# A change to a kernel

A Trainium2 kernel in raw Bass. Each change is traced through the code before it is run; then its result is given, and at the end why.

## The inputs

From the reference program:

~~~python
kernel_name = 'mk_gnn_resnorm_d4_gnn_r8_260f5a'
~~~

The reference program's inputs, by name, type and shape:

~~~text
x: float32 [1250, 512]
src: int32 [21250]
dst: int32 [21250]
edge_attr_4: float32 [21250, 4]
edge_attr_8: float32 [21250, 8]
L0_gnn_W_gat: float32 [512, 512]
L0_gnn_att_src: float32 [8, 64]
L0_gnn_att_dst: float32 [8, 64]
L0_gnn_gat_bias: float32 [512]
L0_gnn_bn_gamma: float32 [512]
L0_gnn_bn_beta: float32 [512]
L0_gnn_W_skip: float32 [512, 512]
L0_gnn_b_skip: float32 [512]
L1_gnn_W_up0: float32 [128, 128]
L1_gnn_W_up1: float32 [128, 128]
L1_gnn_W_mlp1: float32 [8, 64]
L1_gnn_W_mlp2: float32 [64, 64]
L1_gnn_W_mlp3: float32 [64, 64]
L1_gnn_W_mlp4: float32 [64, 512]
L1_gnn_W_out0: float32 [256, 128]
L1_gnn_W_out1: float32 [256, 128]
L2_gnn_W: float32 [512, 512]
L2_gnn_a: float32 [1024, 1]
L2_gnn_base_w: float32 [512, 512]
L2_gnn_spline_w: float32 [512, 512, 8]
L3_gnn_w: float32 [512, 1024]
~~~

## The kernel

This version passes the check below. Parts that the changes do not touch are left out, as marked.

~~~python
import numpy as np
import concourse.bass as bass
from concourse import mybir
from contextlib import ExitStack
N, D, E = 1250, 512, 21250
H, C = 8, 64
MUL, HID = 128, 64
NP, NB = 125, 10
KT = D // 128
EC = E // NP
GT = 4
GS = GT * 128
G = (E + NB * (GS - 1)) // GS
G += G % 2
RW = 16
R_DL, R_SRCF, R_SRCI, R_Y, R_F = 0, 1, 2, 4, 8
NEG = -1.0e30
SLOPE = 0.2
EPS = 1e-5
# ... lines 20 to 25 stand in the diff
SILU2 = 1.679177
WR = 5
DB = 32
NDB = -(-N // DB)
TP = 2 * GT
NT = G * GT
LEAD = 2
HALF = N // 2 + 1
SPAN = 2 * HALF
NBK = 2 * NB
NPAIR = NT // 2
WP = 4
SKIP0 = 3
NQ = 4
NDG = G // 2
DGB = 4
NSM = 17
AHEAD = 3
assert NB % WR == 0 and G % 4 == 0
HB = NB // 2
assert E + NDB * 127 <= NT * 128 and G % 4 == 0
assert NP * NB == N and NP * EC == E and ROUNDS * SB == EC and ROUNDS % 2 == 1
class Chain:
    def __init__(self, eng, sem):
        self.eng, self.sem, self.n, self.i, self.per, self.at = eng, sem, 0, None, 0, 0
    def link(self, ins):
        ins.then_inc(self.sem, 1)
        self.at += 1
        if self.i is None:
            self.n, self.at = self.n + self.at, 0
            self.eng.wait_ge(self.sem, self.n)
        else:
            self.eng.wait_ge(self.sem, self.i * self.per + (self.n + self.at))
    def trail(self, ins):
        ins.then_inc(self.sem, 1)
        self.at += 1
        self.eng.wait_ge(self.sem, (0 if self.i is None else self.i * self.per) + (self.n + self.at - 1))
    def enter(self, i, per):
        self.i, self.per, self.at = i, per, 0
    def leave(self, times):
        assert self.at == self.per, (self.at, self.per)
        self.n += times * self.per
        self.i, self.at = None, 0
def build(nc, a, out):
    f32, i32, u32 = mybir.dt.float32, mybir.dt.int32, mybir.dt.uint32
    f32r = mybir.dt.float32r
    bf16, f16, u16 = mybir.dt.bfloat16, mybir.dt.float16, mybir.dt.uint16
    ALU = mybir.AluOpType
    ACT = mybir.ActivationFunctionType
    X = mybir.AxisListType.X
    ctx = ExitStack()
    with ctx:
        def sb(name, shape, dt=f32):
            return ctx.enter_context(nc.sbuf_tensor(name, shape, dt))
        def dram(name, shape, dt=f32):
            return nc.dram_tensor(name, shape, dt, kind="Internal").ap()
        def sem(name):
            return ctx.enter_context(nc.semaphore(name))
        recs = dram("recs", (128 * NT, RW))
        as_rows = dram("as_rows", (2 * H, N))
        uv_rows = dram("uv_rows", (2 * H, N))
        den_rows = dram("den_rows", (H, N))
        rec_rows = dram("rec_rows", (H, N))
        h3_rows = dram("h3_rows", (G // 2, 128, GS))
        xup = dram("xup", (N, D))
        x_sb = sb("x_sb", [NP, NB, D])
        cnt_d = sb("cnt_d", [NP, NB * SPAN], u16)
# ... lines 93 to 105 left out
        iota_src = sb("iota_src", [128, N], f16)
        iota_dst = sb("iota_dst", [128, NP], f32)
        gblk = sb("gblk", [1, NPAIR // WP], i32)
        w32, gcol_k = sb("w32", [NBK, WP]), sb("gcol_k", [NBK, 1])
        epsc = sb("epsc", [128, 1])
        mv = sb("mv", [NP, NB, 2])
        bst = sb("bst", [NP, NB, 6])
        rstd = sb("rstd", [NP, NB])
        deg = sb("deg", [NP, NB])
        ARENA = 29550
        arena = sb("arena", [128, ARENA])
        def at(off, shape, dt=f32):
            size = int(np.prod(shape[1:]))
            words = size if dt in (f32, f32r, i32, u32) else (size + 1) // 2
            assert off + words <= ARENA
            v = arena[:shape[0], off:off + words]
            if dt != f32:
                v = v.bitcast(dt)
            if len(shape) == 3:
                v = v.rearrange("p (a b) -> p a b", a=shape[1])
            if len(shape) == 4:
                v = v.rearrange("p (a b c) -> p a b c", a=shape[1], b=shape[2])
            return v
        PS = ctx.enter_context(nc.psum_tensor("PS", [128, 8, 512], f32))
        o = [0]
        def nxt(shape, dt=f32):
            v = at(o[0], shape, dt)
            o[0] += int(np.prod(shape[1:]))
            return v
        srci, dsti = nxt([NP, EC], i32), nxt([NP, EC], i32)
        dstf, blk, posf = (nxt([NP, EC]) for _ in range(3))
        pos = nxt([NP, EC], u32)
        o[0] += 2 * NB * EC
        a4, a8, rec = nxt([NP, EC, 4]), nxt([NP, EC, 8]), nxt([NP, EC, RW])
        EMP = NT // 4
        tot, base = nxt([NP, NBK]), nxt([NP, NBK])
        ngi, ngf, gend, gbase = nxt([128, NBK], i32), nxt([128, NBK]), nxt([128, NBK]), nxt([128, NBK])
        ind_k = nxt([NBK, NPAIR])
        empty = nxt([128, EMP, RW])
        assert o[0] <= 12000
        b_rows = at(12000, [128, D])
        xT = at(13000, [128, KT, N])
        w_gat, w_skip = at(18000, [128, KT, D]), at(20048, [128, KT, D])
        att_d = at(22096, [128, KT, 2 * H])
        wgT = at(26000, [128, KT, D])
        h_sb = at(23120, [NP, NB, D])
        wa = sb("wa", [128, KT, 32])
        rows4 = cnt_s[:, 2:4, :].rearrange("p a n -> p (a n)").bitcast(f32)
        blk_i, dl_i = at(12520, [NP, EC], i32), at(12790, [NP, EC], i32)
        blk_e = at(12700, [NP, EC], f16)
        mask_e = cnt_s[:].rearrange("p b n -> p (b n)")[:, 0:NDB * EC].rearrange("p (b e) -> p b e", b=NDB)
        cum_e = cnt_d[:, 0:NDB * EC].bitcast(f16).rearrange("p (b e) -> p b e", b=NDB)
        val_e = at(1020, [NP, NDB, EC], u16)
        mask_k, cum_k, val_k = at(1020, [NP, NBK, EC], u16), at(2720, [NP, NBK, EC], f16), at(4420, [NP, NBK, EC], u16)
        id_k, half_k = blk_e, posf
        sc = sb("sc", [NP, NB, 2 * H])
        rows16 = cnt_s[0:2 * H, 0:2, :].rearrange("p a n -> p (a n)").bitcast(f32)
        mx1 = sb("mx1", [NP, NB])
        mxh = sb("mxh", [NP, H, NB])
        uv = sb("uv", [NP, NB, 2 * H])
        c8 = sb("c8", [NP, 2, NB])
        c2 = sb("c2", [NP, 2, NB])
        sc8 = sb("sc8", [NP, H, NB])
        sc2 = sb("sc2", [NP, H, NB])
        rden = sb("rden", [NP, NB])
        tile_i, lane_i = dsti, blk.bitcast(i32)
# ... lines 172 to 178 stand in the diff
        tile_oh = cnt_s[:].rearrange("p b n -> p (b n)")[:, 4 * N:4 * N + SBUFS * PR * 2 * NT].bitcast(f16)\
            .rearrange("p (a c t) -> p a c t", a=SBUFS * PR, t=2)
        srt_s, srt_d = sb("srt_s", [128, NT]), sb("srt_d", [128, NT], f16)
        oh_src = at(1020, [128, 2 * WP, 640], bf16)
        oh_dst = at(11000, [128, 2 * WP, 2 * NP], bf16).rearrange("p a (c t) -> p a c t", t=2)
        cnt_f = at(1020, [NP, 2, N])
        rec_sb = at(9300, [128, NDG, 2 * GT * RW])
        cnt_ev = at(28300, [NP, 3, HALF], u16)
        nomask = at(13000, [NP, NB, N], bf16)
        as_b = at(2000, [NP, 2, N])
        junk = at(4600, [NP, 2, N], bf16)
        uvrow_sb = at(28300, [2 * H, N])
        UV = at(0, [NP, 2, 2, N])
        wt = at(5000, [NP, WR, N])
        OT = at(13000, [128, KT, N])
        hs = at(19300, [NP, NB, 3 * C])
        rrow = at(21400, [128, N])
        drow = at(28300, [128, N])
        dcol = sb("dcol", [NP, 2, NB])
        rcol = sb("rcol", [NP, 2, NB])
        fT = at(5900, [128, 2, GS])
        hid1, hid2, hid3 = at(19300, [128, 4, GS]), at(21348, [128, 3, GS]), at(7600, [128, 3, GS])
        w_m1, w_m2, w_m3 = sb("w_m1", [128, 128]), sb("w_m2", [128, 128]), sb("w_m3", [128, 128])
        bnp = sb("bnp", [128, 3, KT])
        bst1 = sb("bst1", [128, KT, 5, 6])
        mv1 = sb("mv1", [128, KT, 2])
        scl1 = sb("scl1", [128, KT])
        shf1 = sb("shf1", [128, KT])
        acc = at(0, [128, NDB * 256])
        ring = at(10240, [128, 2 * GT, D])
        xT1 = at(14336, [128, KT, N])
        xup_st = at(19500, [NP, 2, D])
        prod = at(14336, [128, 4, 8 * MUL])
        sel4 = at(18944, [128, 4, 4 * DB])
        eq4 = at(19500, [128, 2, 4 * DB])
        h3 = at(23530, [128, 2, GS])
        w_up0, w_up1 = at(25504, [128, MUL]), at(25632, [128, MUL])
        w_m4 = at(25952, [128, 4 * MUL])
        w_o0, w_o1 = at(26464, [128, 2, MUL]), at(26720, [128, 2, MUL])
        msgT = at(10240, [128, 8, NDB * DB])
        gidx = sb("gidx", [128, 2, TP], u32)
        gslot = sb("gslot", [128, 2, TP * RW])
        P50 = at(0, [NP, NB, N])
        UV2 = at(12500, [NP, 2, N])
        t2, e2 = at(15000, [NP, 2, N]), at(17500, [NP, 2, N])
        wa2 = sb("wa2", [128, KT, 32])
        rows4b = at(0, [128, N])
        w_l2a, w_l2b = at(0, [128, 3, D]), at(7000, [128, D])
        w2T = at(9300, [128, KT, D])
        expw = sb("expw", [1, 1])
        a2r, a2 = sb("a2r", [2 * KT, 128]), sb("a2", [128, 2, KT])
        xT2 = at(20480, [128, KT, N])
        st_b = at(10800, [NP, N])
        nomask2 = at(12100, [NP, NB, N], bf16)
        junk2 = at(18800, [NP, 2, N], bf16)
        aggr = at(16600, [128, KT, N])
        rden2 = at(21700, [128, N])
        Psum = at(25500, [NP, N])
        aggT = at(0, [128, KT, N])
        basis = at(5000, [128, 2, KT * HB * NP])
        w_sp = at(12500, [128, 2, KT * D])
        sv, sa, sbb, sa2, sb2 = (at(o, [128, KT * HB * NP]) for o in (10000, 16600, 19100, 21600, 24100))
        cen = sb("cen", [128, NSPL])
        cslot = sb("cslot", [128, 2])
        w_l3 = at(0, [128, 2 * KT, D])
        cnt50 = at(4100, [NP, NB, N])
# ... lines 245 to 333 left out
        s_scattered0 = sem("s_scattered0")
# ... lines 335 to 340 left out
        s_lane_cp = sem("s_lane_cp")
# ... lines 342 to 443 left out
        def _(sp):
# ... lines 445 to 479 left out
            sp.wait_ge(s_scattered0, 16 * SB * (ROUNDS // 2 + 1))
            sp.wait_ge(s_scattered1, 16 * SB * (ROUNDS // 2))
# ... lines 482 to 542 left out
        def _(pool):
# ... lines 544 to 571 left out
            for c in range(EC):
# ... lines 573 to 587 left out
                pool.dma_start(dcol[:], den_rows[bass.ds(i * 2, 2), :].rearrange("h (p j) -> p h j", p=NP)).then_inc(s_den_io, 16)
                pool.wait_ge(s_rrow_ok, i + 1)
                pool.nop(nofuse=True)
                pool.dma_start(rec_rows[bass.ds(i * 2, 2), :].rearrange("h (p j) -> p h j", p=NP), rcol[:]).then_inc(s_den_io, 16)
                pool.wait_ge(s_den_io, i * 96 + 64)
                pool.wait_ge(s_norm_ok, i + 1)
                pool.nop(nofuse=True)
                for q in range(2):
                    pool.dma_start(rrow[q * C:(q + 1) * C, :], rec_rows[bass.ds(i * 2 + q, 1), :].to_broadcast([C, N]))\
                        .then_inc(s_den_io, 16)
            pool.wait_ge(s_gelu_ok, 1)
            pool.memset(acc, 0.0).then_inc(s_acc_zero, 1)
            for sl in range(2):
                pool.wait_ge(s_xup_out0 if sl == 0 else s_xup_out1, 16 * NB // 2)
            with pool.Fori(0, G // 4) as i:
                for par in range(2):
                    pool.wait_ge(s_gld_in0 if par == 0 else s_gld_in1, i * 16 + 16)
                    pool.nop(nofuse=True)
                    g3 = gld[:, par, :]
                    pool.wait_ge(s_sel_ok, i * (2 * TP) + (TP * par + TP))
                    pool.nop(nofuse=True)
                    pool.tensor_copy(gidx[:, par, :], g3.bitcast(u32).rearrange("p (t k) -> p t k", k=RW)[:, :, R_SRCI])
                    pool.tensor_copy(gslot[:, par, :], g3).then_inc(s_gidx_ok, 1)
                    pool.wait_ge(s_gidx_ok, i * 2 + (par + 1))
                    pool.nop(nofuse=True)
                    for m in range(TP):
                        if m % 2 == 0:
                            pool.wait_ge(s_prod_ok, i * (2 * TP) + (TP * par + m + 2))
                            pool.nop(nofuse=True)
                        pool.indirect_dma_start(out=ring[:, m, :], out_offset=None, in_=xup,
                                                in_offset=bass.IndirectOffsetOnAxis(gidx[:, par, m:m + 1], 0))\
                            .then_inc(s_gath[m], 16)
            pool.wait_ge(s_sp_free, 2 + 2 * (NSPL + 1))
            for k in range(NB):
                pool.tensor_copy(cnt50[:, k, :], cnt_s[:, k, :]).then_inc(s_p3_ok, 1)
        @block.tensor
        def _(pe):
            t = nc.tensor
            def transposes(src, ready, done, copied, banks, copied0=0):
                for b in range(NB):
                    if ready is not None:
                        pe.wait_ge(*ready(b))
                    if b >= 2:
                        pe.wait_ge(copied, copied0 + b - 1)
                    for k in range(KT):
                        ins = t.transpose(PS[:, banks[b % 2], k * 128:k * 128 + NP], src(b, k), ident[:NP, :NP])
                    ins.then_inc(done, 1)
            def node_product(lhs, rhs, nk, done, copied, banks, cols=D):
                for b in range(NB):
                    if b >= 2:
                        pe.wait_ge(copied, b - 1)
                    for k in range(nk):
                        ins = t.matmul(PS[:NP, banks[b % 2], 0:cols], lhs(b, k), rhs(k), start=(k == 0), stop=(k == nk - 1))
                    ins.then_inc(done, 1)
            def blk_of(v):
                return lambda b, k: v[:, k, b * NP:(b + 1) * NP]
            def uv_transposes(src, nr, done, b0):
                for b in range(NB):
                    ins = t.transpose(PS[:nr, b0 + b // 4, (b % 4) * NP:(b % 4 + 1) * NP], src[:, b, 0:nr], ident[:NP, :NP])
                ins.then_inc(done, 1)
            pe.wait_ge(s_consts, 1)
            pe.wait_ge(s_tot_ok, 1)
            t.matmul(PS[:NP, 1, 0:NDB], upper[:NP, :NP], tot_e[:], start=True, stop=True)
            t.matmul(PS[:, 1, 64:64 + NDB], ones[:NP, 0:128], tot_e[:], start=True, stop=True).then_inc(s_order_ps, 1)
            def count_order():
                pe.wait_ge(s_tot_ok, 2)
                t.matmul(PS[:NP, 0, 0:NBK], upper[:NP, :NP], tot, start=True, stop=True)
# ... lines 655 to 661 stand in the diff
                        ins = t.matmul(PS[:, q, 0:NT], lane[:, r, :, e], tile_oh[:, r, :, e],
                                       start=(j == 0 and n == 0), stop=(j == ROUNDS - 1 and n == SB - 1))
                ins.then_inc(s_order_ps, 1)
            def x_block(b):
                if b % HB == 0:
                    pe.wait_ge(s_x_in if b == 0 else s_x_in1, 16)
                if b >= 2:
                    pe.wait_ge(s_xt_cp, b - 1)
                for k in range(KT):
                    ins = t.transpose(PS[:, 4 + b % 2, k * 128:k * 128 + NP], x_sb[:, b, k * 128:(k + 1) * 128], ident[:NP, :NP])
                ins.then_inc(s_xt_ps, 1)
            def node_block(b, w, done, copied):
                if b >= 2:
                    pe.wait_ge(copied, b - 1)
                for k in range(KT):
                    ins = t.matmul(PS[:NP, 6 + b % 2, :], xT[:, k, b * NP:(b + 1) * NP], w[:, k, :], start=(k == 0), stop=(k == KT - 1))
                ins.then_inc(done, 1)
            def quad_rows(w, xt, q, bank, done):
                n0, n1 = q * 512, min(N, (q + 1) * 512)
                for k in range(KT):
                    ins = t.matmul(PS[32 * k:32 * k + 32, bank, 0:n1 - n0], w[:, k, :], xt[:, k, n0:n1], start=True, stop=True,
                                   tile_position=(0, 32 * k))
                ins.then_inc(done, 1)
            def row_part(q):
                if q == 2:
                    pe.wait_ge(s_r4_cp, 2)
                pe.wait_ge(s_r4_cp, q + 1)
                n0, n1 = q * 512, min(N, (q + 1) * 512)
                t.matmul(PS[:2 * H, 2 + q % 2, 0:n1 - n0], sel_r[:NP], rows4[:, n0:n1], start=True, stop=True).then_inc(s_rows_ps, 1)
            def w_transposed(c):
                if c >= 2:
                    pe.wait_ge(s_wa_cp, c - 1)
                for k in range(KT):
                    ins = t.transpose(PS[:, 2 + c % 2, k * 128:(k + 1) * 128], w_gat[:, k, c * 128:(c + 1) * 128], ident[:])
                ins.then_inc(s_wt_ps, 1)
            def gat_block(b):
                pe.wait_ge(s_xt_cp, b + 1)
                node_block(b, w_gat, s_h_ps, s_h_cp)
            for b in range(NB):
                x_block(b)
            pe.wait_ge(s_w0_in, 16 * (1 + 2 * H))
            for b in range(HB):
                gat_block(b)
            for c in range(KT):
                w_transposed(c)
            pe.wait_ge(s_wa_cp, KT)
            for m in range(KT):
                for c in range(KT):
                    ins = t.matmul(PS[:, 2, m * 2 * H:(m + 1) * 2 * H], wgT[:, c, m * 128:(m + 1) * 128], att_d[:, c, :],
                                   start=(c == 0), stop=(c == KT - 1))
            ins.then_inc(s_wt_ps, 1)
            gat_block(HB)
            count_order()
            for b in range(HB + 1, NB - 2):
                gat_block(b)
            pe.wait_ge(s_order_cp, 2)
            t.matmul(PS[:NDB, 3, 0:1], gbase_e[0:1, :], ones[0:1, 0:1], start=True, stop=True)
            t.matmul(PS[:NBK, 3, 8:9], gbase[0:1, :], ones[0:1, 0:1], start=True, stop=True).then_inc(s_gc_ps, 1)
            for j in range(ROUNDS):
                sort_batch(j)
                if j in (3, 8):
                    gat_block(NB - 2 + j // 8)
                if j == ROUNDS - 4:
                    pe.wait_ge(s_wa_cp, KT + 1)
                    pe.wait_ge(s_gc_cp, 1)
                    quad_rows(wa, xT, 0, 2, s_r4_ps)
                    quad_rows(wa, xT, 1, 3, s_r4_ps)
                if j == ROUNDS - 3:
                    pe.wait_ge(s_r4_cp, 1)
                    quad_rows(wa, xT, 2, 2, s_r4_ps)
                if j == ROUNDS - 2:
# ... lines 733 to 1065 left out
                for k in range(NB):
                    if b == 0:
                        pe.wait_ge(s_p3_ok, k + 1)
                    ins = t.matmul(PS[:NP, b % 2, :], cnt50[:, k, b * NP:(b + 1) * NP], z_sb[:, k, :],
                                   start=(k == 0), stop=(k == NB - 1))
                ins.then_inc(s_y3_ps, 1)
        @block.scalar
        def _(act):
            A = nc.scalar.activation
            act.dma_start(x_sb[:, 0:HB, :], a["x"].rearrange("(b p) n -> p b n", p=NP)[:, 0:HB, :]).then_inc(s_x_in, 16)
            act.dma_start(w_gat, kview(a["L0_gnn_W_gat"])).then_inc(s_w0_in, 16)
            def ln_sqrt(layer, b):
                act.wait_ge(s_ln_var, (layer - 1) * NB + b + 1)
                A(rstd[:, b:b + 1], mv[:, b, 1:2], ACT.Sqrt, bias=epsc[:NP, :]).then_inc(s_ln_sd, 1)
            def evac_T(dst, done, copied, banks, layer=0, then=None):
                if layer:
                    ln_sqrt(layer, 0)
                for b in range(NB):
                    if layer and b + 1 < NB:
                        ln_sqrt(layer, b + 1)
                    act.wait_ge(done, b + 1)
                    A(dst[:, :, b * NP:(b + 1) * NP],
                      PS[:, banks[b % 2], :].rearrange("p (k n) -> p k n", k=KT)[:, :, 0:NP], ACT.Copy).then_inc(copied, 1)
                    if then and b >= 1:
                        then(b - 1)
                if then:
                    then(NB - 1)
            def evac_uv(dst, nr, b0, ok, done):
                act.wait_ge(done, 1)
                for q in range(3):
                    n0, n1 = q * 4 * NP, min(N, (q + 1) * 4 * NP)
                    ins = A(dst[:, n0:n1], PS[:nr, b0 + q, 0:n1 - n0], ACT.Copy)
                ins.then_inc(ok, 1)
            def scale_lanes(j):
                act.wait_ge(s_lane_ok, j + 1)
                if j >= SBUFS:
                    act.wait_ge(s_order_ps, 3 + j - SBUFS)
                for n in range(SB):
                    r, e, c = (j % SBUFS) * PR + n // 2, n % 2, j * SB + n
                    ins = A(lane_dl[:, r, :, e], lane_oh[:, r, :, e], ACT.Copy, scale=dl1[:, c:c + 1])
                ins.then_inc(s_lane_cp, 1)
            def gat_out(b):
                act.wait_ge(s_h_ps, b + 1)
                A(h_sb[:, b, :], PS[:NP, 6 + b % 2, :], ACT.Copy).then_inc(s_h_cp, 1)
            def w_transposed(c):
                act.wait_ge(s_wt_ps, c + 1)
                A(wgT[:, c, :], PS[:, 2 + c % 2, :], ACT.Copy).then_inc(s_wa_cp, 1)
            for b in range(NB):
                act.wait_ge(s_xt_ps, b + 1)
                A(xT[:, :, b * NP:(b + 1) * NP],
                  PS[:, 4 + b % 2, :].rearrange("p (k n) -> p k n", k=KT)[:, :, 0:NP], ACT.Copy).then_inc(s_xt_cp, 1)
            for b in range(HB):
                gat_out(b)
            for c in range(KT):
                w_transposed(c)
            act.wait_ge(s_wt_ps, KT + 1)
            act.wait_ge(s_const0, 1)
            A(wa[:, :, 0:2 * H], PS[:, 2, 0:KT * 2 * H].rearrange("p (k n) -> p k n", k=KT), ACT.Copy).then_inc(s_wa_cp, 1)
            for b in range(HB, NB - 2):
                gat_out(b)
            def quad_out(q, bank):
                n0, n1 = q * 512, min(N, (q + 1) * 512)
                act.wait_ge(s_r4_ps, q + 1)
                A(rows4[:, n0:n1], PS[:NP, bank, 0:n1 - n0], ACT.Copy).then_inc(s_r4_cp, 1)
            def rows_out(q):
                n0, n1 = q * 512, min(N, (q + 1) * 512)
# ... lines 1132 to 1138 stand in the diff
                    quad_out(0, 2)
                    quad_out(1, 3)
                if j == ROUNDS - 2:
                    quad_out(2, 2)
                if j == ROUNDS - 1:
                    rows_out(0)
                    rows_out(1)
            rows_out(2)
            act.wait_ge(s_order_cp, 4)
            def counts_out(n):
                act.wait_ge(s_cnt_ps, n + 1)
                if n >= 3:
                    act.wait_ge(s_cnt_flushed, n - 2)
                psv = PS[:NP, 2 * (n % 3):2 * (n % 3) + 2, :].rearrange("p a n -> p (a n)")[:, 0:HALF]
                A(cnt_ev[:, n % 3, :], psv, ACT.Copy).then_inc(s_cnt_left, 1)
            def skip_out(b):
                act.wait_ge(s_skip_ps, b + 1)
                A(x_sb[:, b, :], PS[:NP, 6 + b % 2, :], ACT.Copy).then_inc(s_skip_cp, 1)
            for n in range(NPAIR):
                counts_out(n)
                if n == 1:
                    act.wait_ge(s_cols_ps, 1)
                    A(sc[:].rearrange("p b n -> p (b n)"), PS[:NP, 6, 0:NB * 2 * H], ACT.Copy).then_inc(s_cols_cp, 1)
                b, part = (n - SKIP0) // (2 * (KT + 1)), (n - SKIP0) % (2 * (KT + 1))
                if part == 2 * KT + 1 and 0 <= b < NB:
                    skip_out(b)
            act.wait_ge(s_rows_out, 16)
            for b in range(NB):
                act.wait_ge(s_cntt_ps, b + 1)
                for q in range(3):
                    j0, j1 = 4 * q, min(NB, 4 * q + 4)
                    ins = A(cnt_s[:, j0:j1, b * NP:(b + 1) * NP],
                            PS[:NP, 3 * (b % 2) + q, 0:(j1 - j0) * NP].rearrange("p (j n) -> p j n", n=NP), ACT.Copy)
                ins.then_inc(s_cnts_cp, 1)
            act.wait_ge(s_scattered0, 16 * SB * (ROUNDS // 2 + 1))
            act.wait_ge(s_scattered1, 16 * SB * (ROUNDS // 2))
            recs_by_lane = recs.rearrange("(p d t) k -> p d (t k)", p=128, t=2 * GT)
            act.dma_start(rec_sb[:, 0:2 * DGB, :], recs_by_lane[:, 0:2 * DGB, :]).then_inc(s_recs_clear, 16)
            act.dma_start(rec_sb[:, 2 * DGB:, :], recs_by_lane[:, 2 * DGB:, :]).then_inc(s_rec_ld1, 16)
            sc0 = 8.0 ** -0.5
            sc1 = SILU2 * float(HID) ** -0.5
            def feat_in(blk):
                act.wait_ge(s_ft_ps, blk + 1)
                if blk >= 2:
                    act.wait_ge(s_mlp_ps, mm_no[1, (blk - 2) * 4 + 3])
                w = width(blk) * 128
                A(fT[:, blk % 2, 0:w], PS[:, 6, 0:w], ACT.Copy).then_inc(s_ft_cp, 1)
            def silu1(n):
                w = width(n // 4) * 128
                act.wait_ge(s_mlp_ps, max(mm_no[1, n], mm_no[2, n - 4] if n >= 4 else 0))
                A(hid1[:, n % 4, 0:w], PS[:, n % 4, 0:w], ACT.Silu, scale=sc0).then_inc(s_hid_ok, 1)
            def silu2(n):
                w = width(n // 4) * 128
                act.wait_ge(s_mlp_ps, max(mm_no[2, n], mm_no[3, n - 3] if n >= 3 else 0))
                A(hid2[:, n % 3, 0:w], PS[:, mlp_bank(2, n), 0:w], ACT.Silu, scale=sc1).then_inc(s_hid_ok, 1)
            def silu3(n):
                w = width(n // 4) * 128
                act.wait_ge(s_mlp_ps, mm_no[3, n])
                if n >= 3:
                    act.wait_ge(s_h3_out[n % 3], 16 * (n // 3))
                A(hid3[:, n % 3, 0:w], PS[:, mlp_bank(3, n), 0:w], ACT.Silu, scale=sc1).then_inc(s_hid_ok, 1)
            def hidden_out(n):
                act.wait_ge(s_hid_ok, silu_no[3, n])
                d0, nd = n // 4 * DGB, width(n // 4)
                act.dma_start(h3_rows[d0:d0 + nd, :, n % 4 * 128:(n % 4 + 1) * 128].rearrange("d p n -> p d n"),
                              hid3[:, n % 3, 0:nd * 128].rearrange("p (d n) -> p d n", d=nd)).then_inc(s_h3_out[n % 3], 16)
# ... lines 1205 to 1369 left out
        def _(dve):
# ... lines 1371 to 1386 left out
            v.tensor_copy(tot_e[:, 0:1], cum_e[:, 0, EC - 1:EC])
            v.tensor_tensor(tot_e[:, 1:NDB], cum_e[:, 1:NDB, EC - 1], cum_e[:, 0:NDB - 1, EC - 1], ALU.subtract).then_inc(s_tot_ok, 1)
            dve.wait_ge(s_rec_in, 48)
            v.tensor_copy(rec[:, :, R_DL], dl_i)
            v.tensor_copy(rec[:, :, R_SRCF], srci)
            v.tensor_copy(rec[:, :, R_SRCI].bitcast(i32), srci)
            v.memset(rec[:, :, 3], 0.0)
            v.tensor_copy(rec[:, :, R_Y:R_Y + 4], a4)
            link(v.tensor_copy(rec[:, :, R_F:R_F + 8], a8))
            dve.wait_ge(s_order_ps, 1)
            link(v.tensor_scalar(ngi_e[:], PS[:, 1, 64:64 + NDB], 127.0, None, ALU.add))
            link(v.tensor_scalar(ngi_e[:], ngi_e[:], 7, None, ALU.arith_shift_right))
            link(v.tensor_copy(ngf_e[:], ngi_e[:]))
            dve.wait_ge(s_consts, 1)
            link(v.tensor_tensor_scan(gend_e[:], ones[:, :NDB], ngf_e[:], 0.0, ALU.mult, ALU.add))
            link(v.tensor_tensor(gbase_e[:], gend_e[:], ngf_e[:], ALU.subtract))
            link(v.tensor_scalar(ngf_e[:], gbase_e[:], 128.0, -1.0, ALU.mult, ALU.add))
            link(v.tensor_tensor(ngf_e[:NP, 1:NDB], ngf_e[:NP, 1:NDB], cum_e[:, 0:NDB - 1, EC - 1], ALU.subtract))
            v.tensor_tensor(base_e[:], PS[:NP, 1, 0:NDB], ngf_e[:NP], ALU.add).then_inc(s_order_cp, 1)
            dve.wait_ge(s_order_cp, 1)
            for b in range(NDB):
                ins = v.scalar_tensor_tensor(val_e[:, b, :], cum_e[:, b, :], base_e[:, b:b + 1], mask_e[:, b, :], ALU.add, ALU.mult)
            link(ins)
            m = NDB
            while m > 1:
                hf = m // 2
                link(v.tensor_tensor(val_e[:, 0:hf, :], val_e[:, 0:hf, :], val_e[:, m - hf:m, :], ALU.add))
                m -= hf
            link(v.tensor_copy(pos.bitcast(i32), val_e[:, 0, :]))
            v.tensor_scalar(blk_i, pos.bitcast(i32), 127, None, ALU.bitwise_and)
            link(v.tensor_scalar(dl_i, pos.bitcast(i32), 7, None, ALU.arith_shift_right))
            link(v.tensor_scalar(blk_i, blk_i, float(NT), None, ALU.mult))
            v.tensor_tensor(pos.bitcast(i32), dl_i, blk_i, ALU.add).then_inc(s_rec_ok, 1)
            v.tensor_copy(dstf, dsti)
            v.tensor_scalar(half_k, rec[:, :, R_SRCF], float(HALF), None, ALU.is_ge)
            dve.wait_ge(s_rec_ok, 1)
            link(v.tensor_scalar(blk_i, dsti, 8388, 4194, ALU.mult, ALU.add))
            link(v.tensor_scalar(dl_i, blk_i, 20, None, ALU.arith_shift_right))
            link(v.tensor_copy(blk, dl_i))
            v.scalar_tensor_tensor(dl1, blk, float(-NP), dstf, ALU.mult, ALU.add)
            link(v.scalar_tensor_tensor(id_k, blk, 2.0, half_k, ALU.mult, ALU.add))
            v.tensor_scalar(dl1, dl1, 1.0, None, ALU.add)
            v.scalar_tensor_tensor(src_f, half_k, float(-HALF), rec[:, :, R_SRCF], ALU.mult, ALU.add)
            for b in range(NBK):
                ins = v.tensor_scalar(mask_k[:, b, :], id_k, float(b), None, ALU.is_equal)
            link(ins)
            link(v.tensor_tensor_scan(cum_k.rearrange("p b e -> p (b e)"), mask_k.rearrange("p b e -> p (b e)"),
                                      mask_k.rearrange("p b e -> p (b e)"), 0.0, ALU.add, ALU.max))
            v.tensor_copy(tot[:, 0:1], cum_k[:, 0, EC - 1:EC])
            v.tensor_tensor(tot[:, 1:NBK], cum_k[:, 1:NBK, EC - 1], cum_k[:, 0:NBK - 1, EC - 1], ALU.subtract).then_inc(s_tot_ok, 1)
            dve.wait_ge(s_order_ps, 2)
            link(v.tensor_scalar(ngi, PS[:, 0, 32:32 + NBK], 255.0, None, ALU.add))
            link(v.tensor_scalar(ngi, ngi, 8, None, ALU.arith_shift_right))
            link(v.tensor_copy(ngf, ngi))
            link(v.tensor_tensor_scan(gend, ones[:, :NBK], ngf, 0.0, ALU.mult, ALU.add))
            link(v.tensor_tensor(gbase, gend, ngf, ALU.subtract))
            link(v.tensor_scalar(ngf, gbase, 256.0, -1.0, ALU.mult, ALU.add))
            link(v.tensor_tensor(ngf[:NP, 1:NBK], ngf[:NP, 1:NBK], cum_k[:, 0:NBK - 1, EC - 1], ALU.subtract))
            v.tensor_tensor(base, PS[:NP, 0, 0:NBK], ngf[:NP], ALU.add).then_inc(s_order_cp, 1)
            dve.wait_ge(s_order_cp, 2)
            for b in range(NBK):
                ins = v.scalar_tensor_tensor(val_k[:, b, :], cum_k[:, b, :], base[:, b:b + 1], mask_k[:, b, :], ALU.add, ALU.mult)
            link(ins)
            m = NBK
            while m > 1:
                hf = m // 2
                link(v.tensor_tensor(val_k[:, 0:hf, :], val_k[:, 0:hf, :], val_k[:, m - hf:m, :], ALU.add))
                m -= hf
            link(v.tensor_copy(blk_i, val_k[:, 0, :]))
# ... lines 1456 to 1461 stand in the diff
            for j in range(ROUNDS):
                if j >= SBUFS:
                    dve.wait_ge(s_order_ps, 3 + j - SBUFS)
                rs = slice((j % SBUFS) * PR, (j % SBUFS + 1) * PR)
                def of_pairs(vals, width):
                    return vals[:, j * SB:(j + 1) * SB].rearrange("p (a t) -> p a t", t=2).unsqueeze(2)\
                        .to_broadcast([NP, PR, width, 2])
                def numbers(width):
                    return iota2[:NP, 0:2 * width].rearrange("p (c t) -> p c t", t=2).unsqueeze(1).to_broadcast([NP, PR, width, 2])
# ... lines 1471 to 1476 stand in the diff
                    if j == 8:
                        ins.then_inc(s_const0, 1)
                if j == 10:
                    dve.wait_ge(s_small_in, 16 * NSM)
                    for k in range(KT):
                        d = w_skip[:, k, k * 128:(k + 1) * 128]
                        v.tensor_tensor(d, d, ident[:], ALU.add)
                    dve.wait_ge(s_gc_ps, 1)
                    v.tensor_copy(gcol_k[:], PS[:NBK, 3, 8:9])
                    v.tensor_copy(gcol[:], PS[:NDB, 3, 0:1]).then_inc(s_gc_cp, 1)
            dve.wait_ge(s_gc_cp, 1)
            v.tensor_scalar(ind_k, iota_src[:NBK, 0:NPAIR], gcol_k[:, 0:1], None, ALU.is_ge)
            v.tensor_scalar(ind[:].rearrange("p i m -> p (i m)"), iota_src[:NDB, 0:NT], gcol[:, 0:1], None, ALU.is_ge).then_inc(s_ind_ok, 1)
            dve.wait_ge(s_const0, 2)
            dve.wait_ge(s_gc_ps, 2)
            v.tensor_scalar(gpk[:].rearrange("p w i -> p (w i)"), PS[0:1, 7, 0:G], -float(1 + 64 + 64 ** 2 + 64 ** 3), None, ALU.add)\
                .then_inc(s_gc_cp, 1)
            v.tensor_scalar(gblk[:], PS[0:1, 7, G:G + NPAIR // WP], -float(1 + 32 + 32 ** 2 + 32 ** 3), None, ALU.add).then_inc(s_gc_cp, 1)
            dve.wait_ge(s_order_ps, ROUNDS + 2)
            v.tensor_copy(srt_s[:], PS[:, 0, 0:NT]).then_inc(s_order_cp, 1)
            v.tensor_scalar(srt_d[:], PS[:, 1, 0:NT], -1.0, None, ALU.add).then_inc(s_order_cp, 1)
            dve.wait_ge(s_gc_cp, 3)
            dve.wait_ge(s_order_cp, 4)
            def dst_onehots(w):
                if w >= 2:
                    dve.wait_ge(s_cnt_ps, WP * (w - 1))
                v.tensor_tensor(oh_dst[:, w % 2 * WP:(w % 2 + 1) * WP],
                                iota2[:, 0:2 * NP].rearrange("p (c t) -> p c t", t=2).unsqueeze(1).to_broadcast([128, WP, NP, 2]),
                                srt_d[:, 2 * WP * w:2 * WP * (w + 1)].rearrange("p (a t) -> p a t", t=2).unsqueeze(2)
                                .to_broadcast([128, WP, NP, 2]), ALU.is_equal).then_inc(s_oha_ok, 1)
            def src_onehots(n):
                if n >= WP:
                    dve.wait_ge(s_cnt_ps, n - WP + 1)
                for e in range(2):
                    ins = v.tensor_scalar(oh_src[:, 2 * (n % WP) + e, 0:HALF], iota_src[:, 0:HALF],
                                          srt_s[:, 2 * n + e:2 * n + e + 1], None, ALU.is_equal)
                ins.then_inc(s_oh_ok, 1)
            def flush_counts(n, word):
                dve.wait_ge(s_cnt_left, n + 1)
                if n >= 1:
                    dve.wait_ge(s_cnt_flushed, n)
                k = ((word >> (5 * (n % WP))) & 31).with_bounds(min_val=0, max_val=NBK - 1)
                dstv = cnt_d[:, bass.ds(k * HALF, HALF)]
                v.tensor_tensor(dstv, cnt_ev[:, n % 3, :], dstv, ALU.add).then_inc(s_cnt_flushed, 1)
            for n in range(NPAIR + 2):
                if n % WP == 0 and n < NPAIR:
                    dst_onehots(n // WP)
                if n < NPAIR:
                    src_onehots(n)
                if n >= 2:
                    if (n - 2) % WP == 0:
                        word = dve.value_load(gblk[0:1, (n - 2) // WP:(n - 2) // WP + 1], min_val=0, max_val=32 ** 4 - 1)
                    flush_counts(n - 2, word)
            dve.wait_ge(s_cnt_flushed, NPAIR)
            cd = cnt_d[:].rearrange("p (b n) -> p b n", n=SPAN)[:, :, 0:N]
            for b in range(NB):
                if b >= 2:
                    dve.wait_ge(s_cntt_ps, b - 1)
                v.tensor_copy(cnt_f[:, b % 2, :], cd[:, b, :]).then_inc(s_cntf_ok, 1)
            def make_mask(mk, cm, loops):
                link(v.tensor_scalar(mk, cm, 0.0, NEG, ALU.is_equal, ALU.mult))
                if loops:
                    for b in range(NB):
                        d = mk[:, b, b * NP:(b + 1) * NP]
                        ins = v.scalar_tensor_tensor(d, ident[:NP, :NP], 0.0, d, ALU.is_equal, ALU.mult)
                    link(ins)
# ... lines 1543 to 1567 left out
            def softmax_terms(nh, center, neigh, mxv, guard):
# ... lines 1569 to 1571 left out
                link(v.scalar_tensor_tensor(mt, mt, SLOPE, mt, ALU.mult, ALU.max))
                link(v.tensor_tensor(uv[:, :, 0:nh], center, mt3, ALU.subtract))
                link(v.scalar_tensor_tensor(uv[:, :, nh:2 * nh], center, SLOPE, mt3, ALU.mult, ALU.subtract))
                v.tensor_scalar(sc8[:, 0:nh, :], neigh, 1.0 - SLOPE, None, ALU.mult)
                link(v.tensor_scalar(sc2[:, 0:nh, :], neigh, SLOPE, None, ALU.mult))
# ... lines 1577 to 1588 left out
            def p_tile(dst, e, cm, ok):
                v.scalar_tensor_tensor(dst, e, 1.0, cm, ALU.min, ALU.mult).then_inc(ok, 1)
# ... lines 1591 to 1604 left out
            def normalise(i):
                o_i = OT[:, bass.ds(i, 1), :].rearrange("p a n -> p (a n)")
                v.tensor_tensor(o_i, o_i, rrow, ALU.mult).then_inc(s_norm_ok, 1)
# ... lines 1608 to 1652 left out
            link(v.tensor_tensor(scl1[:], scl1[:], bnp[:, 1, :], ALU.mult))
            link(v.tensor_tensor(shf1[:], mv1[:, :, 0], bnp[:, 0, :], ALU.add))
            link(v.tensor_tensor(shf1[:], bnp[:, 0, :], shf1[:], ALU.subtract))
            link(v.tensor_tensor(shf1[:], shf1[:], scl1[:], ALU.mult))
# ... lines 1657 to 1660 left out
            def layernorm(layer, add, had=0):
                n0 = (layer - 1) * NB
                for b in range(NB + 1):
# ... lines 1664 to 1666 left out
                    if b >= 1:
                        dve.wait_ge(s_ln_sd, n0 + b)
                        link(v.reciprocal(rstd[:, b - 1:b], rstd[:, b - 1:b]))
                        v.tensor_scalar(x_sb[:, b - 1, :], x_sb[:, b - 1, :], mv[:, b - 1, 0:1], rstd[:, b - 1:b],
                                        ALU.subtract, ALU.mult).then_inc(s_x_ok, 1)
# ... lines 1672 to 1683 left out
            def products(m, par, n, n_pair, n_gath):
# ... lines 1685 to 1698 left out
                v.tensor_tensor(pr[:, :, 0, :], w[:, 0:3:2, :], xg[:, 0:1, :].to_broadcast([128, 2, MUL]), ALU.mult)
                v.tensor_tensor(pr[:, :, 1:4, :], w[:, 1:4:2, :].unsqueeze(2).to_broadcast([128, 2, 3, MUL]),
                                xg[:, 1:4, :].unsqueeze(1).to_broadcast([128, 2, 3, MUL]), ALU.mult).then_inc(s_prod_ok, 1)
# ... lines 1702 to 1728 left out
            def add2(b):
                dve.wait_ge(s_y1_ps, b + 1)
                v.scalar_tensor_tensor(x_sb[:, b, 0:MUL], PS[:NP, 4 + b % 2, 0:MUL], oscale, x_sb[:, b, 0:MUL], ALU.mult, ALU.add)
                xv = x_sb[:, b, MUL:D].rearrange("p (u m) -> p m u", m=3)
                v.scalar_tensor_tensor(xv, PS[:NP, 4 + b % 2, MUL:D].rearrange("p (m u) -> p m u", m=3), oscale, xv,
                                       ALU.mult, ALU.add).then_inc(s_y1_cp, 1)
                dve.wait_ge(s_y1_cp, b + 1)
            layernorm(2, add2)
            link(v.tensor_scalar(nomask2, cnt_s[:], 0.0, NEG, ALU.is_equal, ALU.mult))
# ... lines 1738 to 1742 left out
            link(v.scalar_tensor_tensor(mx1[:], mx1[:], 0.5 * NEG, mx1[:], ALU.is_gt, ALU.mult))
# ... lines 1744 to 1765 left out
            link(v.tensor_scalar(cen[:], cen[:], -KAPPA, KAPPA * (1.0 + 1.0 / STEP), ALU.mult, ALU.add))
# ... lines 1767 to 1773 left out
            for half in range(2):
                cols = slice(half * HB * NP, (half + 1) * HB * NP)
                v.tensor_tensor(aggT[:, :, cols], aggr[:, :, cols],
                                rden2[:, cols].unsqueeze(1).to_broadcast([128, KT, HB * NP]), ALU.mult).then_inc(s_aggT_ok, 1)
            dve.wait_ge(s_aggT_ok, 2)
            for half in range(2):
                with dve.Fori(0, NSPL // 2) as i:
                    ch.enter(i, 4)
                    for par in range(2):
# ... lines 1783 to 1788 left out
                        link(v.tensor_tensor(sa2, sa2, sa, ALU.mult))
                        dve.wait_ge(s_sq2_ok, i * 4 + (16 * half + 2 * par + 2))
                        link(v.tensor_tensor(sb2, sb2, sbb, ALU.mult))
                        dve.wait_ge(s_sp_free, i * 2 + (9 * half + par + 2))
                        v.scalar_tensor_tensor(basis[:, slot, :], sb2, 4.0, sa2, ALU.mult, ALU.subtract).then_inc(s_basis_ok, 1)
# ... lines 1794 to 1807 left out
            def add4(b):
                dve.wait_ge(s_y3_ps, b + 1)
                v.tensor_scalar(fin[:, b % 2, :], PS[:NP, b % 2, :], deg[:, b:b + 1], None, ALU.mult).then_inc(s_fin_ok, 1)
# ... lines 1811 to 1842 left out
~~~

## The check

Each version is built for the chip and then run in the instruction-level simulator with its race detector on. The run must end, and the outputs must be finite and agree with the reference within bounds. A version can fail by a data race, a semaphore race, a deadlock, NaN or inf, wrong values, a read of memory that it has not written, or a refusal by the build. The simulator fills memory that was never written with NaN and refuses most reads of bytes that still belong to an earlier tile. The race detector takes semaphore waits and drains, with what follows from them, as order. Queue order serves between TensorE's matmuls and transposes, except in the row-tile case below; on another engine it does not order a compute instruction's write after an earlier compute instruction's read, whatever the distance. It also counts as data races, when nothing orders them, two engines on one PSUM bank and 32-partition quadrant, reads included; two matmuls from different row tiles of one tiling mode into one bank and quadrant; and two Pool instructions in which different Q7 cores both read or both write the same 16 partitions, the cores being counted from each operand's start partition. A wait on an engine's compute instruction covers its earlier compute instructions. Most reads of SBUF or PSUM bytes last written under another tensor's name are refused, padding included.

## Change 1, to the kernel above

~~~diff
--- before.py
+++ after.py
@@ -20,6 +20,7 @@
 SB = 10
 ROUNDS = EC // SB
 SBUFS = 3
+TAIL = 4
 NSPL = 8
 STEP = 2.0 / 5
 KAPPA = (1.0 / 6.0) ** (1.0 / 3.0)
@@ -172,7 +173,7 @@
         tile_f, lane_f = dstf.bitcast(f16)[:, 0:EC], posf.bitcast(f16)[:, 0:EC]
         src_f = dstf.bitcast(f16)[:, EC:2 * EC]
         PR = SB // 2
-        dl1 = at(6200, [NP, EC])
+        dl1, dl1_h = at(6200, [NP, EC]), at(6376, [NP, EC], f16)
         iota2 = sb("iota2", [128, 2 * NT], f16)
         lane_oh, lane_src, lane_dl = (at(off, [NP, SBUFS * PR, 2 * 128], f16).rearrange("p a (c t) -> p a c t", t=2)
                                       for off in (9980, 1020, 2940))
@@ -655,7 +656,7 @@
                 t.matmul(PS[:, 0, 32:32 + NBK], ones[:NP, 0:128], tot, start=True, stop=True).then_inc(s_order_ps, 1)
             def sort_batch(j):
                 pe.wait_ge(s_sort_ok, j + 1)
-                pe.wait_ge(s_lane_cp, j + 1)
+                pe.wait_ge(s_lane_cp, min(j + 1, ROUNDS - TAIL))
                 for n in range(SB):
                     r, e = (j % SBUFS) * PR + n // 2, n % 2
                     for q, lane in enumerate((lane_src, lane_dl)):
@@ -1132,7 +1133,8 @@
                 act.wait_ge(s_rows_ps, q + 1)
                 A(rows16[:, n0:n1], PS[:2 * H, 2 + q % 2, 0:n1 - n0], ACT.Copy).then_inc(s_rows_cp, 1)
             for j in range(ROUNDS):
-                scale_lanes(j)
+                if j < ROUNDS - TAIL:
+                    scale_lanes(j)
                 if j in (4, 9):
                     gat_out(NB - 2 + j // 9)
                 if j == ROUNDS - 3:
@@ -1456,6 +1458,7 @@
             link(v.tensor_scalar(tile_i, blk_i, 7, None, ALU.arith_shift_right))
             link(v.tensor_scalar(lane_i, blk_i, 127, None, ALU.bitwise_and))
             v.tensor_copy(tile_f, tile_i)
+            v.tensor_copy(dl1_h, dl1)
             link(v.tensor_copy(lane_f, lane_i))
             v.tensor_reduce(sel_r[:], ident[:].rearrange("p (k r) -> p r k", k=KT)[:, 0:2 * H, :], X, ALU.add)
             dve.wait_ge(s_recs_clear, 16 * NQ)
@@ -1471,6 +1474,8 @@
                 v.tensor_tensor(lane_oh[:, rs], numbers(128), of_pairs(lane_f, 128), ALU.is_equal).then_inc(s_lane_ok, 1)
                 v.tensor_tensor(tile_oh[:, rs], numbers(NT), of_pairs(tile_f, NT), ALU.is_equal)
                 dve.wait_ge(s_lane_ok, j + 1)
+                if j >= ROUNDS - TAIL:
+                    v.tensor_tensor(lane_dl[:, rs], lane_oh[:, rs], of_pairs(dl1_h, 128), ALU.mult)
                 v.tensor_tensor(lane_src[:, rs], lane_oh[:, rs], of_pairs(src_f, 128), ALU.mult).then_inc(s_sort_ok, 1)
                 if 4 <= j < 9:
                     ins = v.memset(cnt_d[:, (j - 4) * 2 * SPAN:(j - 3) * 2 * SPAN], 0)
~~~

### Trace

1. The diff, hunk by hunk.
 - Hunk 1 adds `TAIL = 4`. With EC = 170 and SB = 10, ROUNDS = 17, so the tail is rounds 13 to 16.
 - Hunk 2 adds `dl1_h = at(6376, [NP, EC], f16)` in the arena.
 - Hunk 3 caps the PE wait on `s_lane_cp` at 13.
 - Hunk 4 drops `scale_lanes(j)` on ACT for j >= 13.
 - Hunk 5 adds a DVE copy from `dl1` to `dl1_h` before `link(v.tensor_copy(lane_f, lane_i))`.
 - Hunk 6 adds a DVE product into `lane_dl[:, rs]` for the tail rounds, before the `s_sort_ok` increment.

2. Counts. ACT increments `s_lane_cp` once per round 0 to 12, 13 in all. PE waits min(j + 1, 13): 1 at j = 0, 9 at j = 8, 13 at j = 12 and 13 at j = 16. Every wait can be met, so the cap does not deadlock.

3. Does PE read the DVE-made `lane_dl` in order? At j = 13 the product precedes the `lane_src` product, which carries `then_inc(s_sort_ok, 1)`. PE waits `s_sort_ok >= 14`, and a wait on a compute instruction covers that engine's earlier compute instructions. Ordered.

4. Removing `scale_lanes` removes the ACT waits on `s_lane_ok` and `s_order_ps` for the tail. Is the slot free for DVE? At j = 13 the slot is 1, last used in round 10. DVE waits `s_order_ps >= 3 + 13 - 3 = 13`: two order increments plus rounds 0 to 10 make 13. PE's round 10 itself waited `s_lane_cp >= 11`, so ACT's write of that slot and its read of `lane_oh` are behind it. At j = 15, slot 0, DVE waits 15; that is round 12, in which PE waited `s_lane_cp >= 13`. At j = 16 the wait is 16, which is round 13, with no ACT access. All closed.

5. ACT's other work in the tail: `quad_out(0, 2)` at j = 14 waits `s_r4_ps`, raised by PE after `sort_batch(13)`. That wait still holds the copy back without `scale_lanes`.

6. Operands. The product takes f16 `lane_oh` [125, 5, 128, 2] and `of_pairs(dl1_h, 128)`, the same shape as the `src_f` product. Values of `dl1` run 1 to 125, exact in f16. `dl1_h` is read from round 13, and the following linked `lane_f` copy raises the semaphore that also covers the `dl1_h` copy. `dl1` itself was finished before several later links. Legal and ordered.

7. What bytes does `dl1_h` occupy? `at` takes words = (170 + 1) // 2 = 85, so words 6376 to 6460 inclusive. `dl1` spans 6200 to 6369, so those two do not meet.

8. Neighbours from `nxt`: six arrays of 170 words end at 1020; `o[0] += 2 * NB * EC` adds 3400, giving 4420; `a4` adds 680, giving 5100; `a8` adds 1360, giving 6460. Therefore `rec` covers 6460 to 9179. `val_k` ends at 6120 and `lane_dl` at 4860, both clear. Words 6376 to 6459 lie in `a8`, already copied into `rec`. Word 6460, however, is `rec[:, 0, 0]`, that is `R_DL` of each partition's first edge record. Elements 168 and 169 of `dl1_h` overwrite it on 125 partitions.

9. Is `rec` dead by then? `rec` is filled before the order phase; `pos` is finished with `.then_inc(s_rec_ok, 1)`, and Pool has `for c in range(EC):` whose completions appear as `s_scattered0` and `s_scattered1`, 16 * SB * 9 and 16 * SB * 8, i.e. 170 DMAs. These put records into `recs`, later loaded to `rec_sb`. The scatter body is left out, but it must read `rec[:, c, :]` by its role.

10. Is the new write ordered with the read of record 0? Between `s_rec_ok` and the new copy DVE waits on `s_rec_ok`, `s_order_ps`, `s_order_cp` and its own chain; none counts scatter completions. `dve.wait_ge(s_recs_clear, 16 * NQ)` stands after the copy and counts the clearing DMAs. So nothing printed keeps the write behind the DMA read: engines and DMA queues are independent, and no printed wait or drain before the copy shows DVE that the DMA's read has finished. Whether an unseen Pool wait delays the scatter past the copy cannot be read here. If it did, the scattered destination slot number would be two packed f16 values instead of an index, so the record's message would be lost.

11. Weighing. The semaphore schedule and operands hold; the fault is the one-word overlap at 6460. The unordered DVE write against Pool's scatter DMA read of `rec[:, 0, :]` is expected to be met first, as a data race; wrong values are the second candidate, should hidden waits order the scatter after the copy.

Verdict before the run: it fails with a data race (chance of passing: 5 in 100).

### Result

The version failed with a data race.

~~~text
RaceCondition: Single-core race (core 0)
WRITE(arena) without proper synchronization with prior op READ(arena) that updates s_scattered0 to 16, but this WRITE only waited on s_scattered0 >= 0. The prior op is SDMA packets on SWDGE queue 0 (qPoolDynamic) engines 0,1,2,3,4 (#0 on engine 0).
Prior Instruction I-371 :  PL DMACopy out=[dt.float32@recs_set:[[16, 26624], [1, 16]]] in=[dt.float32@arena_set+6460:[[29550, 125], [1, 16]], dt.uint32@arena_set+850:[[29550, 125], [1, 1]], R[Pool_last_index_369]] queue=qPoolDynamic mode=Copy oob_is_err=True cce_op=AluOpType.bypass single_packet=False ant_dge_precooked=False  update:S[s_scattered0]+=16
Current Instruction I-6225 : DVE TensorCopy out=[dt.float16@arena_set+12752:[[59100, 125], [1, 170]]] in=[dt.float32@arena_set+6200:[[29550, 125], [1, 170]]] 
~~~

## Trying a fix

Step 8 found this overlap and step 10 the missing order. The DVE write starts at f16 element 12752, word 6376, and its 170 elements reach word 6460, where the s_scattered0 DMA reads `rec`. The copy must end below 6460; words 6370 to 6454 are free.

~~~diff
--- before.py
+++ after.py
@@ -174,5 +174,5 @@
         src_f = dstf.bitcast(f16)[:, EC:2 * EC]
         PR = SB // 2
-        dl1, dl1_h = at(6200, [NP, EC]), at(6376, [NP, EC], f16)
+        dl1, dl1_h = at(6200, [NP, EC]), at(6370, [NP, EC], f16)
         iota2 = sb("iota2", [128, 2 * NT], f16)
         lane_oh, lane_src, lane_dl = (at(off, [NP, SBUFS * PR, 2 * 128], f16).rearrange("p a (c t) -> p a c t", t=2)
~~~

`dl1` ends at word 6369 and `dl1_h` then ends at 6454, five words short of the last one before `rec`. The words belong to `a8`, whose copy into `rec` is linked long before. No semaphore count or space total changes. The remaining risk is a left-out view or an order fault in the tail rounds that the first race hid; the printed waits for slots, `lane_oh` and `lane_dl` appear complete. Chance of passing: 90 in 100.

The patched version passed the check.

The pass confirms that the move to word 6370 removes the race and that no second fault was hidden, in the simulator; the patched version was not run on a chip. It cures the fault and gives up nothing of the change. "must end below 6460" holds only for a place before `rec`; another free place would do. That words 6370 to 6454 are "free" guesses at views in left-out lines.

## Why change 1 failed

The deciding rule is that an engine's write into bytes which an earlier DMA reads must be ordered after that DMA's completion, by a wait on it or by what follows from other waits or drains. The Trainium skill's page on DMA says the completion semaphore is the ordering a kernel author has.

Before the change no such wait was needed here: `val_k` ends at word 6119 and `dl1` at 6369, both short of `rec`. Nothing printed orders the new pair on a chip either. If the copy landed first, the scattered record would carry a corrupt `R_DL`; how likely that timing is, and what the output would show, is not run.

The trace in hindsight. Steps 8 and 10 decided it, and both hold on the overlap and on the missing wait.

Step 9 rested on left-out lines: that the scatter reads `rec[:, c, :]` "by its role" was inferred. The message confirms it for the first record. Step 10's doubt about unseen waits is settled for the order that was missing: DVE had waited only for `s_scattered0 >= 0`. Its claim that the record's message would be lost rests on consumers of `R_DL` that are not printed, and stays not run. The second candidate, wrong values, comes from the same overlap, so the patched version does not have it.

To carry over. When a new view is placed by a hand-chosen offset in a shared arena, work out its first and last words and compare them with every view whose bytes may still be in use. If they overlap, look for what orders the new write after each earlier access of those bytes; for a DMA that reads them, that is its completion, waited for directly or shown through other waits or drains.
